# A change to a kernel

A Trainium2 kernel in raw Bass. Each change is traced through the code before it is run; then its result is given, and at the end why.

## The inputs

From the reference program:

~~~python
kernel_name = 'mk_gnn_preln_d1_gnn_r8_569a99'
_drawn_inputs = setup_inputs
def setup_inputs(seed: int=0):
    np.random.seed(seed)
    _w = jnp.asarray
    def _rec_inputs():
        import jax
        import jax.numpy as jnp
        _gk = jax.random.key(seed)
        x = -0.0001006 + 1 * jax.random.normal(jax.random.fold_in(_gk, 1), (6250, 96), jnp.float32)
        _s = jax.random.randint(jax.random.fold_in(_gk, 2), (50000,), 0, 6250, jnp.int32)
        _d = jax.random.randint(jax.random.fold_in(_gk, 3), (50000,), 0, 6250, jnp.int32)
        _loop = jnp.arange(6250, dtype=jnp.int32)
        src = jnp.concatenate([_s, _d, _loop])
        dst = jnp.concatenate([_d, _s, _loop])
        _o = jnp.argsort(dst, stable=True)
        src = src[_o]
        dst = dst[_o]
        edge_attr_96 = 5.93493e-05 + 1.00006 * jax.random.normal(jax.random.fold_in(_gk, 11), (106250, 96), jnp.float32)
        return (x, src, dst, edge_attr_96)
    x, src, dst, edge_attr_96 = _rec_inputs()
    def _L0_gnn_setup():
        import jax, jax.numpy as jnp
        import numpy as np
        N_NODES = 6250
        N_EDGES = 100000
        DIM = 96
        key = jax.random.key(seed)
        k = jax.random.split(key, 6)
        x = jax.random.normal(k[0], (N_NODES, DIM), dtype=jnp.float32)
        edge_index = jax.random.randint(k[1], (2, N_EDGES), 0, N_NODES, dtype=jnp.int64)
        edge_attr = jax.random.normal(k[2], (N_EDGES, DIM), dtype=jnp.float32)
        scale = 1.0 / np.sqrt(DIM)
        W1 = jax.random.normal(k[3], (DIM, DIM), dtype=jnp.float32) * scale
        b1 = jnp.zeros((DIM,), dtype=jnp.float32)
        W2 = jax.random.normal(k[4], (DIM, DIM), dtype=jnp.float32) * scale
        b2 = jnp.zeros((DIM,), dtype=jnp.float32)
        return {'x': x, 'edge_index': edge_index, 'edge_attr': edge_attr, 'W1': W1, 'b1': b1, 'W2': W2, 'b2': b2}
    _L0_gnn_all = _L0_gnn_setup()
    _L0_gnn_in = {k: v for k, v in _L0_gnn_all.items() if k in ('W1', 'b1', 'W2', 'b2')}
    del _L0_gnn_all
    return {'x': x, 'src': src, 'dst': dst, 'edge_attr_96': edge_attr_96, 'L0_gnn_W1': _L0_gnn_in['W1'], 'L0_gnn_b1': _L0_gnn_in['b1'], 'L0_gnn_W2': _L0_gnn_in['W2'], 'L0_gnn_b2': _L0_gnn_in['b2']}
def setup_inputs(seed=0):
    import zlib
    import numpy as np
    out = dict(_drawn_inputs(seed))
    spreads = {'L0_gnn_b1': (0.0, 0.8), 'L0_gnn_b2': (0.0, 0.793)}
    factors = {}
    for name, (base, spread) in spreads.items():
        noise = np.random.default_rng([zlib.crc32(name.encode()), seed]).standard_normal(out[name].shape)
        drawn = base * np.exp(spread * noise) if base else spread * noise
        out[name] = jnp.asarray(drawn.astype(out[name].dtype))
    for name, factor in factors.items():
        out[name] = (out[name] * factor).astype(out[name].dtype)
    return out
~~~

## The kernel

This version passes the check below. Lines that stand in the diff are not repeated here, as marked.

~~~python
from contextlib import ExitStack
import concourse.bass as bass
from concourse import mybir
F32 = mybir.dt.float32
I32 = mybir.dt.int32
ALU = mybir.AluOpType
ACT = mybir.ActivationFunctionType
AX = mybir.AxisListType
def gnn_kernel(nc, x, src, dst, edge_attr, W1, b1, W2, b2, out):
    N, D = x.shape
    E = src.shape[0]
    P = 128
    EPS = 1e-5
    EG = 10
    GE = EG * P
    NG = E // GE
    TE = E - NG * GE
# ... lines 18 to 23 stand in the diff
    NC = N // P
    NM = NC * P
    NT = N - NM
    NB = -(-N // WIN)
    QC = 4
    QN = NC // QC
# ... lines 30 to 36 stand in the diff
        def ps(name, shape):
            return ctx.enter_context(nc.psum_tensor(name, shape, F32))
        def sem(name):
            return ctx.enter_context(nc.semaphore(name))
        def sems(name):
            return [sem(f"{name}{s}") for s in range(NS)]
        h_rows = nc.dram_tensor("h_rows", (N, D), F32, kind="Internal").ap()
        h_rows_main = h_rows[0:NM, :].rearrange("(p c) d -> p (c d)", c=NC)
        xm = sb("xm", [P, NC * D])
        xt = sb("xt", [P, D])
        hm = sb("hm", [P, NC * D])
        ht = sb("ht", [P, D])
        stats = sb("stats", [P, NC + 1, 6])
        mean = sb("mean", [P, NC + 1])
        var = sb("var", [P, NC + 1])
        dif = sb("dif", [P, NC + 1])
        rstd = sb("rstd", [P, NC + 1])
        shift = sb("shift", [P, NC + 1])
        eps = sb("eps", [P, 1])
        sums = sb("sums", [D, N + WIN])
        w1 = sb("w1", [D, D])
        w2b = sb("w2b", [D + 1, D])
        b1c = sb("b1c", [D, 1])
# ... lines 60 to 75 stand in the diff
        tail_dstf = sb("tail_dstf", [1, TE])
        tail_rel = sb("tail_rel", [1, TE])
        tail_far = sb("tail_far", [1, TE])
        tail_relT = sb("tail_relT", [TE, 1])
        tail_base = sb("tail_base", [1, 1])
        tail_top = sb("tail_top", [1, 1])
        spans = sb("spans", [1, NG + 1])
        widest = sb("widest", [1, 1])
        outside = sb("outside", [1, 1], I32)
        bases = sb("bases", [1, NG + 1], I32)
        node_id = sb("node_id", [P, WIN])
        block_id = sb("block_id", [P, WIN])
# ... lines 88 to 93 stand in the diff
        y_ps = [ps(f"y_ps{k}", [P, 512]) for k in range(2)]
        edges_in = sem("edges_in")
        nodes_in = sem("nodes_in")
        weights_in = sem("weights_in")
        consts = sem("consts")
        zeroed = sem("zeroed")
        dve_prep = sem("dve_prep")
        xt_zeroed = sem("xt_zeroed")
        stats_done = sem("stats_done")
        var_done = sem("var_done")
        std_done = sem("std_done")
        scale_done = sem("scale_done")
        h_done = sem("h_done")
        h_stored = sem("h_stored")
        xh_done = sem("xh_done")
        rows_ready = sem("rows_ready")
        list_tr = sem("list_tr")
        list_copied = sem("list_copied")
        bases_tr = sem("bases_tr")
# ... lines 113 to 119 stand in the diff
        relu_done = sems("relu_done")
        picked = sems("picked")
        multiplied = sems("multiplied")
        added = sems("added")
# ... lines 124 to 136 stand in the diff
        sums_done = sem("sums_done")
        y1_ready = sem("y1_ready")
        act1_ready = sem("act1_ready")
        y2_ready = sem("y2_ready")
        out_ready = sem("out_ready")
        out_stored = sem("out_stored")
        LT = 5
        LB = EG // LT
        hcopy_steps = QN + 1
# ... lines 146 to 180 stand in the diff
                sp.wait_ge(out_ready, q * 2 + 2)
                sp.dma_start(out_main[:, bass.ds(q * SC, SC)], xm[:, bass.ds(q * SC, SC)]).then_inc(out_stored, 16)
            sp.wait_ge(out_ready, QN + 1)
            sp.dma_start(out[NM:N, :], out_t[0:NT, :]).then_inc(out_stored, 16)
            sp.wait_ge(out_stored, 16 * (QN // 2 + 1))
        @block.gpsimd
        def _(pool):
            nc.gpsimd.iota(node_id[:, :], pattern=[[1, WIN]], base=0, channel_multiplier=0,
                           allow_small_or_imprecise_dtypes=True).then_inc(consts, 1)
            nc.gpsimd.memset(ident[:, :], 0.0).then_inc(zeroed, 1)
# ... lines 191 to 227 stand in the diff
                    in_offset=bass.IndirectOffsetOnAxis(ap=tail_src[:, 0:1], axis=0),
# ... lines 229 to 236 stand in the diff
            nc.scalar.activation(rstd[:, :], var[:, :], ACT.Sqrt, bias=eps[:, 0:1]).then_inc(std_done, 1)
            act.wait_ge(scale_done, 1)
            with act.Fori(0, NC // 8) as i:
                for k in range(8):
                    c = i * 8 + k
                    nc.scalar.activation(hm[:, bass.ds(c * D, D)], xm[:, bass.ds(c * D, D)], ACT.Relu,
                                         bias=shift[:, bass.ds(c, 1)], scale=rstd[:, bass.ds(c, 1)],
# ... lines 244 to 259 stand in the diff
                nc.scalar.copy(smain[:, q * QC:(q + 1) * QC, :],
# ... lines 261 to 270 stand in the diff
            act.wait_ge(summed[PEELED], ROUNDS + 2)
            nc.scalar.activation(msg[PEELED][0:TE, 0:D], msg[PEELED][0:TE, 0:D], ACT.Relu
# ... lines 273 to 283 stand in the diff
                nc.scalar.activation(msg[0][0:TE, 0:D], msg[0][0:TE, 0:D], ACT.Relu).then_inc(f_relu, 1)
            act.wait_ge(weights_in, 64)
            with act.Fori(0, QN // 2) as q:
                for k in range(2):
                    act.wait_ge(y1_ready, q * 2 + k + 1)
                    nc.scalar.activation(act1[k][0:D, :], tr_ps[k][0:D, :], ACT.Relu, bias=b1c[:, 0:1]
                                         ).then_inc(act1_ready, 1)
            act.wait_ge(y1_ready, QN + 1)
            nc.scalar.activation(act1[0][0:D, 0:NT], tr_ps[0][0:D, 0:NT], ACT.Relu, bias=b1c[:, 0:1]
                                 ).then_inc(act1_ready, 1)
        @block.vector
        def _(dve):
            steps = [0]
            def then(ins):
                steps[0] += 1
                ins.then_inc(dve_prep, 1)
                dve.wait_ge(dve_prep, steps[0])
            nc.vector.memset(xt[:, :], 0.0).then_inc(xt_zeroed, 1)
            for s in range(NS):
                nc.vector.memset(hsrc[s][:, 0:1], 0.0).then_inc(summed[s], 1)
            nc.vector.memset(eps[:, :], EPS).then_inc(f_summed, 1)
# ... lines 305 to 312 stand in the diff
            nc.vector.tensor_reduce(tail_base[:, :], tail_dstf[:, :], AX.X, ALU.min)
            nc.vector.tensor_reduce(tail_top[:, :], tail_dstf[:, :], AX.X, ALU.max)
            then(nc.vector.tensor_reduce(top[:, :], dstf[:, :], AX.X, ALU.max))
            nc.vector.tensor_scalar(rel_row[:, :], dstf[:, :], base[:, 0:1], None, ALU.subtract)
            nc.vector.tensor_copy(bases[0:1, NG:NG + 1], tail_base[:, :])
# ... lines 318 to 323 stand in the diff
                    c = i * 8 + k
                    nc.vector.bn_stats(stats[:, bass.ds(c, 1), :].rearrange("p c s -> p (c s)"),
# ... lines 326 to 348 stand in the diff
            nc.vector.tensor_copy(bases[0:1, 0:NG], y_ps[0][0:1, 0:NG])
# ... lines 350 to 379 stand in the diff
                group(ROUNDS * NS + s, s, ROUNDS)
            s = PEELED
            dve.wait_ge(multiplied[s], ROUNDS)
            nc.vector.tensor_scalar(pick[s][0:TE, 0, :], node_id[0:TE, :], tail_relT[:, 0:1], None,
                                    ALU.is_equal).then_inc(picked[s], 1)
            dve.wait_ge(attr_in[s], 16 * (ROUNDS + 1))
            dve.wait_ge(gathered[s], 16 * EG * ROUNDS + 16)
            nc.vector.tensor_tensor(msg[s][0:TE, 0:D], msg[s][0:TE, 0:D], hsrc[s][0:TE, 0:D], ALU.add
                                    ).then_inc(summed[s], 1)
            first = dve.value_load(bases[0:1, NG:NG + 1], min_val=0, max_val=N - 1)
            dve.wait_ge(multiplied[s], ROUNDS + 1)
            dve.wait_ge(added[s - 1], ROUNDS + 1)
            nc.vector.tensor_tensor(sums[:, bass.ds(first, WIN)], sums[:, bass.ds(first, WIN)],
                                    win_ps[s][0:D, 0:WIN], ALU.add).then_inc(added[s], 1)
            dve.wait_ge(added[s], ROUNDS + 1)
            with dve.If(dve.value_load(outside[0:1, 0:1], min_val=0, max_val=1) == 1):
                nc.vector.tensor_scalar(far_row[:, :], rel_row[:, :], float(WIN), None, ALU.is_ge)
                nc.vector.tensor_scalar(tail_far[:, :], tail_rel[:, :], float(WIN), None, ALU.is_ge)
                nc.vector.tensor_scalar(dstf[:, :], dstf[:, :], 1.0, None, ALU.add)
                then(nc.vector.tensor_scalar(tail_dstf[:, :], tail_dstf[:, :], 1.0, None, ALU.add))
                nc.vector.tensor_tensor(far_row[:, :], far_row[:, :], dstf[:, :], ALU.mult)
                then(nc.vector.tensor_tensor(tail_far[:, :], tail_far[:, :], tail_dstf[:, :], ALU.mult))
# ... lines 402 to 407 stand in the diff
                                          tr_ps[k % 2][:, 0:LT * NG].rearrange("p (j g) -> p g j", j=LT)
                                          ).then_inc(far_copied, 1)
# ... lines 410 to 457 stand in the diff
                    cols = bass.ds((q * 2 + k) * QC * D, QC * D)
                    dve.wait_ge(y2_ready, q * 2 + k + 1)
                    nc.vector.scalar_tensor_tensor(xm[:, cols], y_ps[k][:, 0:QC * D], 0.0, xm[:, cols],
                                                   ALU.max, ALU.add).then_inc(out_ready, 1)
            dve.wait_ge(y2_ready, QN + 1)
            nc.vector.scalar_tensor_tensor(out_t[0:NT, :], y_ps[0][0:NT, 0:D], 0.0, xt[0:NT, :],
                                           ALU.max, ALU.add).then_inc(out_ready, 1)
# ... lines 465 to 484 stand in the diff
                    pe.wait_ge(h_copied, q - 1)
                for t in range(QC):
                    c = q * QC + t
                    last = nc.tensor.transpose(tr_ps[q % 2][0:D, t * P:(t + 1) * P], hm[:, c * D:(c + 1) * D],
                                               ident[:, :])
                last.then_inc(h_tr, 1)
            pe.wait_ge(h_copied, QN - 1)
# ... lines 492 to 504 stand in the diff
                window(s, ROUNDS)
            s = PEELED
            pe.wait_ge(picked[s], ROUNDS + 1)
            pe.wait_ge(added[s], ROUNDS)
            pe.wait_ge(relu_done[s], ROUNDS + 1)
            nc.tensor.matmul(win_ps[s][0:D, 0:WIN], msg[s][0:TE, 0:D], pick[s][0:TE, 0, :], start=True, stop=True
                             ).then_inc(multiplied[s], 1)
            pe.wait_ge(bases_ready, 1)
            with pe.If(pe.value_load(outside[0:1, 0:1], min_val=0, max_val=1) == 1):
                pe.wait_ge(far_rows, 1)
                rows = far_row[:, :].rearrange("g (p j) -> g j p", j=EG)
                for k in range(LB):
                    for t in range(LT):
                        last = nc.tensor.transpose(tr_ps[k % 2][:, t * NG:(t + 1) * NG], rows[:, k * LT + t, :],
# ... lines 519 to 530 stand in the diff
                        last.then_inc(f_multiplied, 1)
# ... lines 532 to 538 stand in the diff
            pe.wait_ge(sums_done, 1)
            smain = sums[:, 0:NM].rearrange("f (p c) -> f c p", c=NC)
            def second_layer(k, cols):
                for t in range(cols):
# ... lines 543 to 557 stand in the diff
            pe.wait_ge(out_ready, QN)
            nc.tensor.matmul(y_ps[0][0:NT, 0:D], act1[0][:, 0:NT], w2b[:, :], start=True, stop=True).then_inc(y2_ready, 1)
_INS = ["x", "src", "dst", "edge_attr_96", "L0_gnn_W1", "L0_gnn_b1", "L0_gnn_W2", "L0_gnn_b2"]
def kernel(**inputs):
    import numpy as _np
    import concourse.bacc as _bacc
    from concourse.bass_utils import run_bass_kernel_spmd as _run
    nc = _bacc.Bacc("TRN2", target_bir_lowering=False, num_devices=1)
    arrays, args = {}, []
    for name in _INS:
        a = _np.ascontiguousarray(inputs[name])
        arrays[name] = a
        args.append(nc.dram_tensor(name, a.shape, mybir.dt.from_np(a.dtype), kind="ExternalInput").ap())
    args.append(nc.dram_tensor("out", arrays["x"].shape, F32, kind="ExternalOutput").ap())
    gnn_kernel(nc, *args)
    r = _run(nc, [arrays], core_ids=[0])
    return r.results[0]["out"]
~~~

## The check

Each version is built for the chip and then run in the instruction-level simulator with its race detector on. The run must end, and the outputs must be finite and agree with the reference within bounds. A version can fail by a data race, a semaphore race, a deadlock, NaN or inf, wrong values, a read of memory that it has not written, or a refusal by the build. The simulator fills memory that was never written with NaN and refuses most reads of bytes that still belong to an earlier tile. The race detector takes semaphore waits and drains, with what follows from them, as order. Queue order serves between TensorE's matmuls and transposes, except in the row-tile case below; on another engine it does not order a compute instruction's write after an earlier compute instruction's read, whatever the distance. It also counts as data races, when nothing orders them, two engines on one PSUM bank and 32-partition quadrant, reads included; two matmuls from different row tiles of one tiling mode into one bank and quadrant; and two Pool instructions in which different Q7 cores both read or both write the same 16 partitions, the cores being counted from each operand's start partition. A wait on an engine's compute instruction covers its earlier compute instructions. Most reads of SBUF or PSUM bytes last written under another tensor's name are refused, padding included.

## Change 1, to the kernel above

~~~diff
--- before.py
+++ after.py
@@ -18,6 +18,7 @@
     assert 0 < TE <= P and NG <= P and TE <= EG
     WIN = 128
     NS = 3
+    FIRST = 0
     ROUNDS = (NG - 2) // NS
     PEELED = NG - ROUNDS * NS
     assert PEELED == 2
@@ -30,7 +31,8 @@
     e_main = edge_attr[0:NG * GE, :].rearrange("(r j) d -> r (j d)", j=EG)
     x_main = x[0:NM, :].rearrange("(p c) d -> p (c d)", c=NC)
     out_main = out[0:NM, :].rearrange("(p c) d -> p (c d)", c=NC)
-    row_i32 = lambda v: v[0:NG * GE].rearrange("(g e) -> g e", e=GE)
+    src_main = src[0:NG * GE].rearrange("(r j) -> r j", j=EG)
+    dst_main = dst[0:NG * GE].rearrange("(g e) -> g e", e=GE)
     with ExitStack() as ctx:
         def sb(name, shape, dt=F32):
             return ctx.enter_context(nc.sbuf_tensor(name, shape, dt))
@@ -60,16 +62,13 @@
         act1 = [sb(f"act1_{k}", [D + 1, QC * P]) for k in range(2)]
         out_t = sb("out_t", [P, D])
         ident = sb("ident", [P, P])
-        src_row = sb("src_row", [NG, GE], I32)
         dst_row = sb("dst_row", [NG, GE], I32)
-        srcf = sb("srcf", [NG, GE])
         dstf = sb("dstf", [NG, GE])
         rel_row = sb("rel_row", [NG, GE])
         far_row = sb("far_row", [NG, GE])
         base = sb("base", [NG, 1])
         top = sb("top", [NG, 1])
         span = sb("span", [NG, 1])
-        srcT = sb("srcT", [P, NG, EG])
         relT = sb("relT", [P, NG, EG])
         tail_src = sb("tail_src", [TE, 1], I32)
         tail_dst = sb("tail_dst", [1, TE], I32)
@@ -88,6 +87,12 @@
         idx = [sb(f"idx{s}", [P, EG], I32) for s in range(NS)]
         hsrc = [sb(f"hsrc{s}", [P, EG * D]) for s in range(NS)]
         msg = [sb(f"msg{s}", [P, EG * D]) for s in range(NS)]
+        e_stats = [sb(f"e_stats{s}", [P, EG, 6]) for s in range(NS)]
+        e_mean = [sb(f"e_mean{s}", [P, EG]) for s in range(NS)]
+        e_var = [sb(f"e_var{s}", [P, EG]) for s in range(NS)]
+        e_dif = [sb(f"e_dif{s}", [P, EG]) for s in range(NS)]
+        e_rstd = [sb(f"e_rstd{s}", [P, EG]) for s in range(NS)]
+        e_shift = [sb(f"e_shift{s}", [P, EG]) for s in range(NS)]
         pick = [sb(f"pick{s}", [P, EG, WIN]) for s in range(NS)]
         win_ps = [ps(f"win_ps{s}", [P, 512]) for s in range(NS)]
         tr_ps = [ps(f"tr_ps{k}", [P, 512]) for k in range(2)]
@@ -113,7 +118,12 @@
         bases_ready = sem("bases_ready")
         h_tr = sem("h_tr")
         h_copied = sem("h_copied")
-        staged = sems("staged")
+        idx_in = sems("idx_in")
+        e_stats_done = sems("e_stats_done")
+        e_var_done = sems("e_var_done")
+        e_std_done = sems("e_std_done")
+        e_scale_done = sems("e_scale_done")
+        e_h_done = sems("e_h_done")
         gathered = sems("gathered")
         attr_in = sems("attr_in")
         summed = sems("summed")
@@ -124,13 +134,12 @@
         far_rows = sem("far_rows")
         far_tr = sem("far_tr")
         far_copied = sem("far_copied")
-        f_staged = sem("f_staged")
+        f_idx_in = sem("f_idx_in")
         f_gathered = sem("f_gathered")
         f_attr_in = sem("f_attr_in")
         f_summed = sem("f_summed")
         f_relu = sem("f_relu")
         f_block = sem("f_block")
-        f_restarted = sem("f_restarted")
         f_picked = sem("f_picked")
         f_multiplied = sem("f_multiplied")
         f_added = sem("f_added")
@@ -146,35 +155,43 @@
         block = ctx.enter_context(nc.Block())
         @block.sync
         def _(sp):
+            def load_idx(g, s, rnd):
+                sp.wait_ge(summed[s], rnd + 1)
+                sp.dma_start(idx[s][:, :], src_main[bass.ds(g * P, P), :]).then_inc(idx_in[s], 16)
+            def load_attr(g, s, rnd):
+                if rnd is not FIRST:
+                    sp.wait_ge(multiplied[s], rnd)
+                sp.dma_start(msg[s][:, :], e_main[bass.ds(g * P, P), :]).then_inc(attr_in[s], 16)
+            load_idx(0, 0, FIRST)
             sp.dma_start(xm[:, :], x_main).then_inc(nodes_in, 16)
             sp.wait_ge(xt_zeroed, 1)
             sp.dma_start(xt[0:NT, :], x[NM:N, :]).then_inc(nodes_in, 16)
-            sp.dma_start(w1[:, :], W1[:, :]).then_inc(weights_in, 16)
-            sp.dma_start(w2b[0:D, :], W2[:, :]).then_inc(weights_in, 16)
-            sp.dma_start(w2b[D:D + 1, :], b2.rearrange("(o d) -> o d", o=1)).then_inc(weights_in, 16)
-            sp.dma_start(b1c[:, :], b1.rearrange("(d o) -> d o", o=1)).then_inc(weights_in, 16)
-            def load_attr(g, s, rnd):
-                sp.wait_ge(multiplied[s], rnd)
-                sp.dma_start(msg[s][:, :], e_main[bass.ds(g * P, P), :]).then_inc(attr_in[s], 16)
+            load_idx(1, 1, FIRST)
+            load_idx(2, 2, FIRST)
             for s in range(NS):
-                load_attr(s, s, 0)
+                load_attr(s, s, FIRST)
             sp.wait_ge(h_done, NC + 1)
             sp.dma_start(h_rows_main, hm[:, :]).then_inc(h_stored, 16)
             sp.dma_start(h_rows[NM:N, :], ht[0:NT, :]).then_inc(h_stored, 16)
             with sp.Fori(1, ROUNDS) as i:
                 for s in range(NS):
+                    load_idx(i * NS + s, s, i)
                     load_attr(i * NS + s, s, i)
             for s in range(PEELED):
+                load_idx(ROUNDS * NS + s, s, ROUNDS)
                 load_attr(ROUNDS * NS + s, s, ROUNDS)
             sp.wait_ge(multiplied[PEELED], ROUNDS)
             sp.dma_start(msg[PEELED][0:TE, 0:D], edge_attr[NG * GE:E, :]).then_inc(attr_in[PEELED], 16)
             sp.wait_ge(bases_ready, 1)
             with sp.If(sp.value_load(outside[0:1, 0:1], min_val=0, max_val=1) == 1):
                 sp.wait_ge(multiplied[0], ROUNDS + 1)
-                with sp.Fori(0, NG) as g:
-                    sp.wait_ge(f_added, g * NB)
-                    sp.dma_start(msg[0][:, :], e_main[bass.ds(g * P, P), :]).then_inc(f_attr_in, 16)
-                sp.wait_ge(f_added, NG * NB)
+                with sp.Fori(1, NG + 1) as nth:
+                    rows = bass.ds((nth - 1) * P, P)
+                    sp.wait_ge(f_summed, nth)
+                    sp.dma_start(idx[0][:, :], src_main[rows, :]).then_inc(f_idx_in, 16)
+                    sp.wait_ge(f_added, (nth - 1) * NB + 1)
+                    sp.dma_start(msg[0][:, :], e_main[rows, :]).then_inc(f_attr_in, 16)
+                sp.wait_ge(f_added, NG * NB + 1)
                 sp.dma_start(msg[0][0:TE, 0:D], edge_attr[NG * GE:E, :]).then_inc(f_attr_in, 16)
             SC = 2 * QC * D
             with sp.Fori(0, QN // 2) as q:
@@ -191,37 +208,39 @@
             pool.wait_ge(zeroed, 1)
             nc.gpsimd.affine_select(out=ident[:, :], in_=ident[:, :], compare_op=ALU.not_equal, fill=1.0,
                                     base=0, pattern=[[-1, P]], channel_multiplier=1).then_inc(consts, 1)
-            def gather(s, nth):
-                pool.wait_ge(h_stored, 32)
-                pool.wait_ge(staged[s], nth)
-                pool.wait_ge(summed[s], nth)
+            def gather(idx_s, hsrc_s, done):
                 for j in range(EG):
                     nc.gpsimd.indirect_dma_start(
-                        out=hsrc[s][:, j * D:(j + 1) * D], out_offset=None, in_=h_rows,
+                        out=hsrc_s[:, j * D:(j + 1) * D], out_offset=None, in_=h_rows,
+                        in_offset=bass.IndirectOffsetOnAxis(ap=idx_s[:, j:j + 1], axis=0),
+                    ).then_inc(done, 16)
+            for s in range(NS):
+                pool.wait_ge(idx_in[s], 16)
+                for j in range(EG):
+                    nc.gpsimd.indirect_dma_start(
+                        out=hsrc[s][:, j * D:(j + 1) * D], out_offset=None, in_=x,
                         in_offset=bass.IndirectOffsetOnAxis(ap=idx[s][:, j:j + 1], axis=0),
                     ).then_inc(gathered[s], 16)
-            with pool.Fori(1, ROUNDS + 1) as nth:
+            with pool.Fori(2 * 16, (ROUNDS + 1) * 16, 16) as arrived:
                 for s in range(NS):
-                    gather(s, nth)
+                    pool.wait_ge(h_stored, 32)
+                    pool.wait_ge(idx_in[s], arrived)
+                    gather(idx[s], hsrc[s], gathered[s])
             for s in range(PEELED):
-                gather(s, ROUNDS + 1)
+                pool.wait_ge(idx_in[s], (ROUNDS + 1) * 16)
+                gather(idx[s], hsrc[s], gathered[s])
             pool.wait_ge(summed[PEELED], ROUNDS + 1)
-            pool.wait_ge(edges_in, 64)
+            pool.wait_ge(edges_in, 48)
             nc.gpsimd.indirect_dma_start(
                 out=hsrc[PEELED][0:TE, 0:D], out_offset=None, in_=h_rows,
                 in_offset=bass.IndirectOffsetOnAxis(ap=tail_src[:, 0:1], axis=0),
             ).then_inc(gathered[PEELED], 16)
             pool.wait_ge(bases_ready, 1)
             with pool.If(pool.value_load(outside[0:1, 0:1], min_val=0, max_val=1) == 1):
-                with pool.Fori(1, NG + 1) as nth:
+                with pool.Fori(16, (NG + 1) * 16, 16) as arrived:
                     pool.wait_ge(h_stored, 32)
-                    pool.wait_ge(f_staged, nth)
-                    pool.wait_ge(f_summed, nth)
-                    for j in range(EG):
-                        nc.gpsimd.indirect_dma_start(
-                            out=hsrc[0][:, j * D:(j + 1) * D], out_offset=None, in_=h_rows,
-                            in_offset=bass.IndirectOffsetOnAxis(ap=idx[0][:, j:j + 1], axis=0),
-                        ).then_inc(f_gathered, 16)
+                    pool.wait_ge(f_idx_in, arrived)
+                    gather(idx[0], hsrc[0], f_gathered)
                 pool.wait_ge(f_summed, NG + 1)
                 nc.gpsimd.indirect_dma_start(
                     out=hsrc[0][0:TE, 0:D], out_offset=None, in_=h_rows,
@@ -229,8 +248,7 @@
                 ).then_inc(f_gathered, 16)
         @block.scalar
         def _(act):
-            act.dma_start(src_row[:, :], row_i32(src)).then_inc(edges_in, 16)
-            act.dma_start(dst_row[:, :], row_i32(dst)).then_inc(edges_in, 16)
+            act.dma_start(dst_row[:, :], dst_main).then_inc(edges_in, 16)
             act.dma_start(tail_src[:, :], src[NG * GE:E].rearrange("(e o) -> e o", o=1)).then_inc(edges_in, 16)
             act.dma_start(tail_dst[:, :], dst[NG * GE:E].rearrange("(o e) -> o e", o=1)).then_inc(edges_in, 16)
             act.wait_ge(var_done, 1)
@@ -244,16 +262,19 @@
                                          ).then_inc(h_done, 1)
             nc.scalar.activation(ht[0:NT, :], xt[0:NT, :], ACT.Relu, bias=shift[0:NT, NC:NC + 1],
                                  scale=rstd[0:NT, NC:NC + 1]).then_inc(h_done, 1)
-            def stage(g, s, rnd):
-                act.wait_ge(gathered[s], 16 * EG * rnd)
-                nc.scalar.copy(idx[s][:, :], srcT[:, bass.ds(g, 1), :].rearrange("p g j -> p (g j)")
-                               ).then_inc(staged[s], 1)
             def relu(s, rnd):
                 act.wait_ge(summed[s], rnd + 2)
                 nc.scalar.activation(msg[s][:, :], msg[s][:, :], ACT.Relu).then_inc(relu_done[s], 1)
-            act.wait_ge(list_copied, 2 * LB + 1)
-            stage(0, 0, 0)
-            stage(1, 1, 0)
+            def normalise_rows(s):
+                act.wait_ge(e_var_done[s], 1)
+                nc.scalar.activation(e_rstd[s][:, :], e_var[s][:, :], ACT.Sqrt, bias=eps[:, 0:1]
+                                     ).then_inc(e_std_done[s], 1)
+                act.wait_ge(e_scale_done[s], 1)
+                for j in range(EG):
+                    row = hsrc[s][:, j * D:(j + 1) * D]
+                    nc.scalar.activation(row, row, ACT.Relu, bias=e_shift[s][:, j:j + 1],
+                                         scale=e_rstd[s][:, j:j + 1]).then_inc(e_h_done[s], 1)
+            normalise_rows(0)
             smain = sums[:, 0:NM].rearrange("f (p c) -> f c p", c=NC)
             for q in range(QN):
                 act.wait_ge(h_tr, q + 1)
@@ -261,10 +282,12 @@
                                tr_ps[q % 2][0:D, 0:QC * P].rearrange("f (c p) -> f c p", c=QC)).then_inc(h_copied, 1)
             act.wait_ge(h_tr, QN + 1)
             nc.scalar.copy(sums[:, NM:N], tr_ps[QN % 2][0:D, 0:NT]).then_inc(h_copied, 1)
-            with act.Fori(0, ROUNDS) as i:
+            relu(0, FIRST)
+            for s in range(1, NS):
+                normalise_rows(s)
+                relu(s, FIRST)
+            with act.Fori(1, ROUNDS) as i:
                 for s in range(NS):
-                    ahead = s + 2
-                    stage(i * NS + ahead, ahead % NS, i + ahead // NS)
                     relu(s, i)
             for s in range(PEELED):
                 relu(s, ROUNDS)
@@ -273,11 +296,7 @@
                                  ).then_inc(relu_done[PEELED], 1)
             act.wait_ge(bases_ready, 1)
             with act.If(act.value_load(outside[0:1, 0:1], min_val=0, max_val=1) == 1):
-                act.wait_ge(gathered[0], 16 * EG * (ROUNDS + 1))
                 with act.Fori(0, NG) as g:
-                    act.wait_ge(f_gathered, 16 * EG * g)
-                    nc.scalar.copy(idx[0][:, :], srcT[:, bass.ds(g, 1), :].rearrange("p g j -> p (g j)")
-                                   ).then_inc(f_staged, 1)
                     act.wait_ge(f_summed, g + 2)
                     nc.scalar.activation(msg[0][:, :], msg[0][:, :], ACT.Relu).then_inc(f_relu, 1)
                 act.wait_ge(f_summed, NG + 2)
@@ -305,8 +324,7 @@
             nc.vector.memset(act1[0][D:D + 1, :], 1.0)
             nc.vector.memset(act1[1][D:D + 1, :], 1.0)
             nc.vector.memset(sums[:, N:N + WIN], 0.0)
-            dve.wait_ge(edges_in, 64)
-            nc.vector.tensor_copy(srcf[:, :], src_row[:, :]).then_inc(rows_ready, 1)
+            dve.wait_ge(edges_in, 48)
             nc.vector.tensor_copy(tail_dstf[:, :], tail_dst[:, :])
             then(nc.vector.tensor_copy(dstf[:, :], dst_row[:, :]))
             nc.vector.tensor_reduce(base[:, :], dstf[:, :], AX.X, ALU.min)
@@ -318,6 +336,19 @@
             nc.vector.tensor_tensor(spans[0:1, NG:NG + 1], tail_top[:, :], tail_base[:, :], ALU.subtract)
             nc.vector.tensor_scalar(tail_rel[:, :], tail_dstf[:, :], tail_base[:, 0:1], None, ALU.subtract)
             nc.vector.tensor_tensor(span[:, :], top[:, :], base[:, :], ALU.subtract).then_inc(rows_ready, 1)
+            def row_variance(stats, mean, dif, var, done):
+                mean_e, ssq_e, mean_o, ssq_o = (stats[:, :, k] for k in (1, 2, 4, 5))
+                nc.vector.tensor_tensor(mean[:, :], mean_e, mean_o, ALU.add)
+                nc.vector.tensor_tensor(dif[:, :], mean_e, mean_o, ALU.subtract)
+                then(nc.vector.tensor_tensor(var[:, :], ssq_e, ssq_o, ALU.add))
+                nc.vector.tensor_scalar(mean[:, :], mean[:, :], 0.5, None, ALU.mult)
+                nc.vector.tensor_scalar(var[:, :], var[:, :], 1.0 / D, None, ALU.mult)
+                then(nc.vector.scalar_tensor_tensor(dif[:, :], dif[:, :], 0.25, dif[:, :], ALU.mult, ALU.mult))
+                nc.vector.tensor_tensor(var[:, :], var[:, :], dif[:, :], ALU.add).then_inc(done, 1)
+            def row_scale(mean, rstd, shift, done):
+                then(nc.vector.reciprocal(rstd[:, :], rstd[:, :]))
+                nc.vector.scalar_tensor_tensor(shift[:, :], mean[:, :], -1.0, rstd[:, :], ALU.mult, ALU.mult
+                                               ).then_inc(done, 1)
             dve.wait_ge(nodes_in, 32)
             with dve.Fori(0, NC // 8) as i:
                 for k in range(8):
@@ -326,23 +357,12 @@
                                        xm[:, bass.ds(c * D, D)]).then_inc(stats_done, 1)
             nc.vector.bn_stats(stats[:, NC, :], xt[:, :]).then_inc(stats_done, 1)
             dve.wait_ge(stats_done, NC + 1)
-            mean_e, ssq_e, mean_o, ssq_o = (stats[:, :, k] for k in (1, 2, 4, 5))
-            nc.vector.tensor_tensor(mean[:, :], mean_e, mean_o, ALU.add)
-            nc.vector.tensor_tensor(dif[:, :], mean_e, mean_o, ALU.subtract)
-            then(nc.vector.tensor_tensor(var[:, :], ssq_e, ssq_o, ALU.add))
-            nc.vector.tensor_scalar(mean[:, :], mean[:, :], 0.5, None, ALU.mult)
-            nc.vector.tensor_scalar(var[:, :], var[:, :], 1.0 / D, None, ALU.mult)
-            then(nc.vector.scalar_tensor_tensor(dif[:, :], dif[:, :], 0.25, dif[:, :], ALU.mult, ALU.mult))
-            nc.vector.tensor_tensor(var[:, :], var[:, :], dif[:, :], ALU.add).then_inc(var_done, 1)
+            row_variance(stats, mean, dif, var, var_done)
             dve.wait_ge(std_done, 1)
-            then(nc.vector.reciprocal(rstd[:, :], rstd[:, :]))
-            nc.vector.scalar_tensor_tensor(shift[:, :], mean[:, :], -1.0, rstd[:, :], ALU.mult, ALU.mult
-                                           ).then_inc(scale_done, 1)
-            for k in range(2 * LB):
+            row_scale(mean, rstd, shift, scale_done)
+            for k in range(LB):
                 dve.wait_ge(list_tr, k + 1)
-                lst = srcT if k < LB else relT
-                j0 = (k % LB) * LT
-                nc.vector.tensor_copy(lst[:, :, j0:j0 + LT],
+                nc.vector.tensor_copy(relT[:, :, k * LT:(k + 1) * LT],
                                       tr_ps[k % 2][:, 0:LT * NG].rearrange("p (j g) -> p g j", j=LT)
                                       ).then_inc(list_copied, 1)
             dve.wait_ge(bases_tr, 1)
@@ -350,30 +370,48 @@
             nc.vector.tensor_copy(spans[0:1, 0:NG], y_ps[0][0:1, P:P + NG])
             then(nc.vector.tensor_copy(tail_relT[:, :], y_ps[0][0:TE, 2 * P:2 * P + 1]))
             then(nc.vector.tensor_reduce(widest[:, :], spans[:, :], AX.X, ALU.max))
-            then(nc.vector.tensor_scalar(outside[:, :], widest[:, :], float(WIN), None, ALU.is_ge))
-            nc.vector.tensor_copy(block_id[:, :], node_id[:, :]).then_inc(bases_ready, 1)
-            nc.vector.memset(dif[:, :], 0.0).then_inc(list_copied, 1)
-            dve.wait_ge(h_done, NC + 1)
-            nc.vector.tensor_tensor(xm[:, :], xm[:, :], hm[:, :], ALU.add)
-            nc.vector.tensor_tensor(xt[0:NT, :], xt[0:NT, :], ht[0:NT, :], ALU.add).then_inc(xh_done, 1)
+            nc.vector.tensor_scalar(outside[:, :], widest[:, :], float(WIN), None, ALU.is_ge).then_inc(bases_ready, 1)
+            def row_moments(s):
+                dve.wait_ge(gathered[s], 16 * EG)
+                for j in range(EG):
+                    nc.vector.bn_stats(e_stats[s][:, j, :], hsrc[s][:, j * D:(j + 1) * D]).then_inc(e_stats_done[s], 1)
+                dve.wait_ge(e_stats_done[s], EG)
+                row_variance(e_stats[s], e_mean[s], e_dif[s], e_var[s], e_var_done[s])
+                dve.wait_ge(e_std_done[s], 1)
+                row_scale(e_mean[s], e_rstd[s], e_shift[s], e_scale_done[s])
             dve.wait_ge(consts, 2)
-            dve.wait_ge(h_copied, hcopy_steps)
+            dve.wait_ge(list_copied, LB)
             dve.wait_ge(bases_ready, 1)
             def group(g, s, rnd):
-                dve.wait_ge(multiplied[s], rnd)
+                if rnd is not FIRST:
+                    dve.wait_ge(multiplied[s], rnd)
                 nc.vector.tensor_tensor(
                     pick[s][:, :, :], node_id[:, :].unsqueeze(1).broadcast_to([P, EG, WIN]),
                     relT[:, bass.ds(g, 1), :].rearrange("p g j -> p (g j)").unsqueeze(2).broadcast_to([P, EG, WIN]),
                     ALU.is_equal).then_inc(picked[s], 1)
                 dve.wait_ge(attr_in[s], 16 * (rnd + 1))
-                dve.wait_ge(gathered[s], 16 * EG * (rnd + 1))
+                if rnd is FIRST:
+                    row_moments(s)
+                    dve.wait_ge(e_h_done[s], EG)
+                else:
+                    dve.wait_ge(gathered[s], 16 * EG * (rnd + 1))
                 nc.vector.tensor_tensor(msg[s][:, :], msg[s][:, :], hsrc[s][:, :], ALU.add).then_inc(summed[s], 1)
                 first = dve.value_load(bases[0:1, bass.ds(g, 1)], min_val=0, max_val=N - 1)
                 dve.wait_ge(multiplied[s], rnd + 1)
-                dve.wait_ge(added[s - 1], rnd + 1 if s else rnd)
+                if s > 0:
+                    dve.wait_ge(added[s - 1], rnd + 1)
+                elif rnd is not FIRST:
+                    dve.wait_ge(added[NS - 1], rnd)
+                else:
+                    dve.wait_ge(h_copied, hcopy_steps)
                 nc.vector.tensor_tensor(sums[:, bass.ds(first, WIN)], sums[:, bass.ds(first, WIN)],
                                         win_ps[s][0:D, 0:WIN], ALU.add).then_inc(added[s], 1)
-            with dve.Fori(0, ROUNDS) as i:
+            for s in range(NS):
+                group(s, s, FIRST)
+            dve.wait_ge(h_done, NC + 1)
+            nc.vector.tensor_tensor(xm[:, :], xm[:, :], hm[:, :], ALU.add)
+            nc.vector.tensor_tensor(xt[0:NT, :], xt[0:NT, :], ht[0:NT, :], ALU.add).then_inc(xh_done, 1)
+            with dve.Fori(1, ROUNDS) as i:
                 for s in range(NS):
                     group(i * NS + s, s, i)
             for s in range(PEELED):
@@ -402,6 +440,8 @@
                 nc.vector.tensor_scalar(far_row[:, :], far_row[:, :], -1.0, None, ALU.add)
                 nc.vector.tensor_scalar(tail_far[:, :], tail_far[:, :], -1.0, None, ALU.add
                                         ).then_inc(far_rows, 1)
+                nc.vector.tensor_copy(block_id[:, :], node_id[:, :]).then_inc(f_block, 1)
+                nc.vector.memset(eps[:, :], EPS).then_inc(f_added, 1)
                 for k in range(LB):
                     dve.wait_ge(far_tr, k + 1)
                     nc.vector.tensor_copy(relT[:, :, k * LT:(k + 1) * LT],
@@ -410,48 +450,43 @@
                 dve.wait_ge(far_tr, LB + 1)
                 nc.vector.tensor_copy(tail_relT[:, :], y_ps[0][0:TE, 0:1]).then_inc(far_copied, 1)
                 dve.wait_ge(far_copied, LB + 1)
-                def add_block(g, w, parts, pattern):
-                    done = g * NB + w
-                    dve.wait_ge(f_multiplied, done)
-                    dve.wait_ge(f_block, done)
-                    pattern(done)
-                    dve.wait_ge(f_picked, done + 1)
+                def restart(nth):
+                    dve.wait_ge(f_block, (nth - 1) * (NB + 1) + 1)
+                    nc.vector.tensor_copy(block_id[:, :], node_id[:, :]).then_inc(f_block, 1)
+                def add_block(nth, w, whole):
+                    dve.wait_ge(f_block, (nth - 1) * (NB + 1) + w + 2)
+                    if whole:
+                        nc.vector.tensor_tensor(
+                            pick[0][:, :, :], block_id[:, :].unsqueeze(1).broadcast_to([P, EG, WIN]),
+                            relT[:, bass.ds(nth - 1, 1), :].rearrange("p g j -> p (g j)").unsqueeze(2)
+                            .broadcast_to([P, EG, WIN]), ALU.is_equal).then_inc(f_picked, 1)
+                    else:
+                        nc.vector.tensor_scalar(pick[0][0:TE, 0, :], block_id[0:TE, :], tail_relT[:, 0:1], None,
+                                                ALU.is_equal).then_inc(f_picked, 1)
+                    done = (nth - 1) * NB + w + 1
+                    dve.wait_ge(f_picked, done)
                     nc.vector.tensor_scalar(block_id[:, :], block_id[:, :], float(WIN), None, ALU.add
                                             ).then_inc(f_block, 1)
-                    dve.wait_ge(f_multiplied, done + 1)
+                    dve.wait_ge(f_multiplied, done)
                     dve.wait_ge(f_added, done)
                     nc.vector.tensor_tensor(sums[:, bass.ds(w * WIN, WIN)], sums[:, bass.ds(w * WIN, WIN)],
                                             win_ps[0][0:D, 0:WIN], ALU.add).then_inc(f_added, 1)
                 with dve.Fori(1, NG + 1) as nth:
-                    g = nth - 1
                     dve.wait_ge(f_attr_in, 16 * nth)
                     dve.wait_ge(f_gathered, 16 * EG * nth)
                     nc.vector.tensor_tensor(msg[0][:, :], msg[0][:, :], hsrc[0][:, :], ALU.add).then_inc(f_summed, 1)
-                    dve.wait_ge(f_block, g * NB)
-                    nc.vector.tensor_copy(block_id[:, :], node_id[:, :]).then_inc(f_restarted, 1)
-                    dve.wait_ge(far_rows, 1)
-                    dve.wait_ge(f_restarted, nth)
+                    restart(nth)
                     with dve.Fori(0, NB) as w:
-                        def whole(done):
-                            nc.vector.tensor_tensor(
-                                pick[0][:, :, :], block_id[:, :].unsqueeze(1).broadcast_to([P, EG, WIN]),
-                                relT[:, bass.ds(g, 1), :].rearrange("p g j -> p (g j)").unsqueeze(2)
-                                .broadcast_to([P, EG, WIN]), ALU.is_equal).then_inc(f_picked, 1)
-                        add_block(g, w, P, whole)
+                        add_block(nth, w, True)
                 dve.wait_ge(f_attr_in, 16 * (NG + 1))
                 dve.wait_ge(f_gathered, 16 * EG * NG + 16)
                 nc.vector.tensor_tensor(msg[0][0:TE, 0:D], msg[0][0:TE, 0:D], hsrc[0][0:TE, 0:D], ALU.add
                                         ).then_inc(f_summed, 1)
-                dve.wait_ge(f_block, NG * NB)
-                nc.vector.tensor_copy(block_id[:, :], node_id[:, :]).then_inc(f_restarted, 1)
-                dve.wait_ge(f_restarted, NG + 1)
+                restart(NG + 1)
                 with dve.Fori(0, NB) as w:
-                    def short(done):
-                        nc.vector.tensor_scalar(pick[0][0:TE, 0, :], block_id[0:TE, :], tail_relT[:, 0:1], None,
-                                                ALU.is_equal).then_inc(f_picked, 1)
-                    add_block(NG, w, TE, short)
-                dve.wait_ge(f_added, (NG + 1) * NB)
-            nc.vector.memset(dif[:, :], 0.0).then_inc(sums_done, 1)
+                    add_block(NG + 1, w, False)
+                dve.wait_ge(f_added, (NG + 1) * NB + 1)
+            nc.vector.memset(e_dif[0][:, :], 0.0).then_inc(sums_done, 1)
             dve.wait_ge(xh_done, 1)
             with dve.Fori(0, QN // 2) as q:
                 for k in range(2):
@@ -465,20 +500,18 @@
         @block.tensor
         def _(pe):
             pe.wait_ge(consts, 2)
-            pe.wait_ge(rows_ready, 2)
-            for k in range(2 * LB):
-                if k >= 2:
-                    pe.wait_ge(list_copied, k - 1)
-                rows = (srcf if k < LB else rel_row)[:, :].rearrange("g (p j) -> g j p", j=EG)
+            pe.wait_ge(rows_ready, 1)
+            rows = rel_row[:, :].rearrange("g (p j) -> g j p", j=EG)
+            for k in range(LB):
                 for t in range(LT):
-                    last = nc.tensor.transpose(tr_ps[k % 2][:, t * NG:(t + 1) * NG],
-                                               rows[:, (k % LB) * LT + t, :], ident[0:NG, 0:NG])
+                    last = nc.tensor.transpose(tr_ps[k % 2][:, t * NG:(t + 1) * NG], rows[:, k * LT + t, :],
+                                               ident[0:NG, 0:NG])
                 last.then_inc(list_tr, 1)
             nc.tensor.transpose(y_ps[0][0:1, 0:NG], base[:, 0:1], ident[0:NG, 0:NG])
             nc.tensor.transpose(y_ps[0][0:1, P:P + NG], span[:, 0:1], ident[0:NG, 0:NG])
             nc.tensor.transpose(y_ps[0][0:TE, 2 * P:2 * P + 1], tail_rel[:, :], ident[0:1, 0:1]
                                 ).then_inc(bases_tr, 1)
-            pe.wait_ge(list_copied, 2 * LB)
+            pe.wait_ge(list_copied, LB)
             pe.wait_ge(h_done, NC + 1)
             for q in range(QN):
                 if q >= 2:
@@ -492,13 +525,16 @@
             nc.tensor.transpose(tr_ps[QN % 2][0:D, 0:NT], ht[0:NT, :], ident[0:NT, 0:NT]).then_inc(h_tr, 1)
             def window(s, rnd):
                 pe.wait_ge(picked[s], rnd + 1)
-                pe.wait_ge(added[s], rnd)
+                if rnd is not FIRST:
+                    pe.wait_ge(added[s], rnd)
                 pe.wait_ge(relu_done[s], rnd + 1)
                 for j in range(EG):
                     last = nc.tensor.matmul(win_ps[s][0:D, 0:WIN], msg[s][:, j * D:(j + 1) * D], pick[s][:, j, :],
                                             start=(j == 0), stop=(j == EG - 1))
                 last.then_inc(multiplied[s], 1)
-            with pe.Fori(0, ROUNDS) as i:
+            for s in range(NS):
+                window(s, FIRST)
+            with pe.Fori(1, ROUNDS) as i:
                 for s in range(NS):
                     window(s, i)
             for s in range(PEELED):
@@ -519,12 +555,13 @@
                                                    ident[0:NG, 0:NG])
                     last.then_inc(far_tr, 1)
                 nc.tensor.transpose(y_ps[0][0:TE, 0:1], tail_far[:, :], ident[0:1, 0:1]).then_inc(far_tr, 1)
+                pe.wait_ge(far_copied, LB + 1)
                 with pe.Fori(1, NG + 1) as nth:
                     pe.wait_ge(far_rows, 1)
                     pe.wait_ge(f_relu, nth)
                     with pe.Fori(0, NB) as w:
                         pe.wait_ge(f_picked, (nth - 1) * NB + w + 1)
-                        pe.wait_ge(f_added, (nth - 1) * NB + w)
+                        pe.wait_ge(f_added, (nth - 1) * NB + w + 1)
                         for j in range(EG):
                             last = nc.tensor.matmul(win_ps[0][0:D, 0:WIN], msg[0][:, j * D:(j + 1) * D],
                                                     pick[0][:, j, :], start=(j == 0), stop=(j == EG - 1))
@@ -532,7 +569,7 @@
                 pe.wait_ge(f_relu, NG + 1)
                 with pe.Fori(0, NB) as w:
                     pe.wait_ge(f_picked, NG * NB + w + 1)
-                    pe.wait_ge(f_added, NG * NB + w)
+                    pe.wait_ge(f_added, NG * NB + w + 1)
                     nc.tensor.matmul(win_ps[0][0:D, 0:WIN], msg[0][0:TE, 0:D], pick[0][0:TE, 0, :],
                                      start=True, stop=True).then_inc(f_multiplied, 1)
             pe.wait_ge(weights_in, 64)
@@ -543,15 +580,20 @@
                     last = nc.tensor.matmul(y_ps[k][:, t * D:(t + 1) * D], act1[k][:, t * P:(t + 1) * P],
                                             w2b[:, :], start=True, stop=True)
                 last.then_inc(y2_ready, 1)
-            with pe.Fori(0, QN // 2) as q:
+            def layers(q):
                 for k in range(2):
-                    pe.wait_ge(act1_ready, q * 2)
+                    if q is not FIRST:
+                        pe.wait_ge(act1_ready, q * 2)
                     nc.tensor.matmul(tr_ps[k][0:D, :], w1[:, :], smain[:, bass.ds((q * 2 + k) * QC, QC), :],
                                      start=True, stop=True).then_inc(y1_ready, 1)
                 for k in range(2):
                     pe.wait_ge(act1_ready, q * 2 + k + 1)
-                    pe.wait_ge(out_ready, q * 2)
+                    if q is not FIRST:
+                        pe.wait_ge(out_ready, q * 2)
                     second_layer(k, QC)
+            layers(FIRST)
+            with pe.Fori(1, QN // 2) as q:
+                layers(q)
             pe.wait_ge(act1_ready, QN)
             nc.tensor.matmul(tr_ps[0][0:D, 0:NT], w1[:, :], sums[:, NM:N], start=True, stop=True).then_inc(y1_ready, 1)
             pe.wait_ge(act1_ready, QN + 1)
~~~

### Trace

1. Hunks in the diff's order.
 - Constants: `FIRST = 0`. Views: `src_main` ([NG*P, EG] rows) and `dst_main` replace `row_i32`.
 - Buffers: `src_row`, `srcf` and `srcT` go. `e_stats`, `e_mean`, `e_var`, `e_dif`, `e_rstd` and `e_shift` come, three of each.
 - Semaphores: `staged`, `f_staged` and `f_restarted` go. `idx_in`, `e_stats_done`, `e_var_done`, `e_std_done`, `e_scale_done`, `e_h_done` and `f_idx_in` come.
 - Sync: `load_idx` is added, `load_attr` changes, the four weight DMAs (`w1`, two parts of `w2b`, `b1c`) are deleted, and the far loop is rewritten.
 - Pool: the first-round gather reads `x`, later rounds read `h_rows`, and `edges_in` is 48.
 - Scalar: one load and `stage` go; `normalise_rows` and a peeled first round come.
 - Vector: helpers `row_variance`, `row_scale` and `row_moments`; relT-only copies; the peeled round; `xm += hm` moved after it; the far path re-counted.
 - Tensor: half the list transposes, a peeled window, `layers(FIRST)` peeled, far counts up by one.

2. Sizes. E = 106250 and GE = 1280 give NG = 83, TE = 10, ROUNDS = 81 // 3 = 27 and PEELED = 2. N = 6250 gives NC = 48, NT = 106, QN = 12. LT = 5 and LB = 2. Removed SBUF per partition is 5120 + 5120 + 3320 bytes. Added is 3 * (240 + 5 * 40) = 1320 bytes. Space shrinks.

3. Do the index loads order themselves against their readers? `load_idx(0, 0, FIRST)` waits `summed[0] >= 1`, given by the hsrc memset. Pool waits `idx_in[0] >= 16`, then issues ten gathers into hsrc[0], giving `gathered[0] = 160`.
 - Round 1: sync waits `summed[s] >= 2`, which the first add gives. That add follows `e_h_done`, hence `gathered`, hence the end of the reads of idx.
 - Pool's `arrived` runs 32, 48, ..., 432, which is 26 trips for rounds 1 to 26. The peeled gathers want 448 = 28 * 16 for s = 0 and 1.
 - Each index DMA on a slot starts only after its predecessor landed, so no count is shared in flight. The hsrc overwrite follows `summed` through `idx_in`.

4. Removed loads of edges: `dst_row`, `tail_src` and `tail_dst` give 48 to `edges_in`, and both waits ask for 48. `rows_ready` now has one increment, on `span`, and TensorE waits 1. `rel_row`, `base` and `tail_rel` are earlier Vector instructions, covered by that wait.

5. List transposes: two chunks use tr_ps[0] and tr_ps[1], each 5 * 83 = 415 columns, under 512. Vector copies each to relT and gives `list_copied = 2`. TensorE waits 2 before it reuses these banks for h. Vector waits 2 before it reads relT. `bases_ready` now sits on `outside`, after the `bases` and `tail_relT` copies.

6. Could the first round lock up? Vector group 0 waits `attr_in[0] >= 16` and `gathered[0] >= 160`. The first comes from a load that sync issues before its `h_done` wait, the second from Pool's gathers, which wait only for an index load that sync also issues before it.
 - `row_moments(0)` writes ten statistics and waits `e_stats_done[0] >= 10`. `row_variance` uses `then` between its dependent stages, then raises `e_var_done[0]`.
 - Scalar has finished h, so `normalise_rows(0)` takes that and raises `e_std_done[0]`. Vector's `row_scale` raises `e_scale_done[0]`, and ten ReLUs raise `e_h_done[0]` to 10.
 - Vector adds, so `summed[0] = 2`. Scalar then copies the 13 h chunks and runs `relu(0, FIRST)`. TensorE's `window(0, FIRST)` gives `multiplied[0] = 1`. Vector waits `h_copied >= 13` before its first sums update. Slots 1 and 2 repeat this without a backward wait.
 - `eps` was written before `var_done`, so its use as a bias is ordered.

7. Middle trip, i = 13, s = 0: Vector waits `multiplied[0] >= 13`, `attr_in >= 224` and `gathered >= 2240`, then `added[2] >= 13`. The peeled round counts one for each, so these match. Tail: `summed[2]` is 1 + 27 = 28 = ROUNDS + 1, and `gathered[2]` reaches 4320 + 16.

8. Moved `xm += hm`: Vector waits `h_done >= 49`, so Scalar's reads of xm are over. Sync's h_rows store reads hm only, and the later writes go to xm. That move is ordered.

9. Far path: sorted edges put about 17 per node, so 1280 edges span roughly 75 nodes against WIN = 128, and `outside` should be 0. The restart count, f_block = (nth-1)*(NB+1)+1, is consistent with one initial copy, one restart and NB additions per group. The initial `f_added` increment explains the raised waits.

10. Removed weight DMAs: who now raises `weights_in`? Previously sync had four loads, each `.then_inc(weights_in, 16)`, total 64. The waits survive: Scalar's `act.wait_ge(weights_in, 64)` before its layer loop and TensorE's `pe.wait_ge(weights_in, 64)` before `sums_done`. The omitted regions all stand in the diff, so each queue is visible in full. The new sync list is index, xm, xt, index, index, attributes, h_rows, further indices and attributes, outputs. Scalar's own DMAs are the three edge loads. Pool issues only gathers. No added line names `weights_in`, `W1`, `W2`, `b1` or `b2` as a DMA source.

11. Consequence followed: after its last `relu_done[2]` and the skipped branch, Scalar stops at `weights_in >= 64` with the value 0. TensorE stops at the same value after its peeled windows, so `y1_ready` and `y2_ready` stay 0. Vector raises `sums_done`, then waits `y2_ready >= 1` for ever. Sync waits `out_ready >= 2` and never issues an output. Unwritten `w1` and `w2b` are never read, since the waits stand in front of them.

12. Weighing: the edge and node phases show no fault that would be met before this point. The missing weight loads leave two waits with no increment at all, on every schedule. The forecast is a hang at the start of the two dense layers.

Verdict before the run: it deadlocks (chance of passing: 3 in 100).

### Result

The version deadlocked.

~~~text
DeadlockException: Deadlock detected!
simulate(): machine quiescent with 5 timeline(s) still parked — deadlock:
  The program has branches, so an instruction said to be still to come may never run.
  Core 0: ACT is stuck at I-800 (RegisterMove, just before kernel.py:308): weights_in (Sem102) is 0 and must be >= 64. Nothing found on this core adds to it.
  Core 0: PE is stuck at I-1741 (EventSemaphore, just before kernel.py:587): weights_in (Sem102) is 0 and must be >= 64. Nothing found on this core adds to it.
  Core 0: DVE is stuck at I-1895 (FusedRegOps, just before kernel.py:495): y2_ready (Sem175) is 0 and must be >= 1. PE I-1748 (Matmult, kernel.py:580) would add 1, but comes 6 instructions after I-1741, where PE is stuck; 4 more instructions would add to it.
  Core 0: SP is stuck at I-1829 (FusedRegOps, just before kernel.py:199): out_ready (Sem176) is 0 and must be >= 2. DVE I-1454 (TensorScalarPtr, kernel.py:495) would add 1, but comes 1 instruction after I-1895, where DVE is stuck; 2 more instructions would add to it.
  Core 0: PL is stuck at I-1815 (EventSemaphore, just after kernel.py:245): barrier_Pool_Activation_PE_DVE_SP_gather (Sem96) is 0 and must be >= 4. DVE I-1810 (Drain, just after kernel.py:498) would add 1, but comes 9 instructions after I-1895, where DVE is stuck; 3 more instructions would add to it.
~~~

## Trying a fix

Step 10 found it: the deleted `weights_in` loads leave ACT and PE facing 0 against 64, and DVE and SP starve behind them as step 11 traces. A repair must supply four increments of 16; sync, before its `h_done` wait, depends on neither parked engine.

~~~diff
--- before.py
+++ after.py
@@ -169,4 +169,8 @@
             load_idx(1, 1, FIRST)
             load_idx(2, 2, FIRST)
+            sp.dma_start(w1[:, :], W1[:, :]).then_inc(weights_in, 16)
+            sp.dma_start(w2b[0:D, :], W2[:, :]).then_inc(weights_in, 16)
+            sp.dma_start(w2b[D:D + 1, :], b2.rearrange("(o d) -> o d", o=1)).then_inc(weights_in, 16)
+            sp.dma_start(b1c[:, :], b1.rearrange("(d o) -> d o", o=1)).then_inc(weights_in, 16)
             for s in range(NS):
                 load_attr(s, s, FIRST)
~~~

Four loads of 16 make exactly the 64 that ACT and PE await, and they fill `w1`, all of `w2b` and `b1c` once, with no earlier reader. No buffer or semaphore is added. The risk is what the hang hid: the peeled `layers(FIRST)` and the output values. `sums_done` covers the last sums update and the earlier reads of `y_ps`, and the `act1_ready` and `out_ready` counts match, so a pass is likely. Chance of passing: 90 in 100.

The patched version passed the check.

The pass confirms that four increments of 16 release ACT and PE, and that the peeled `layers(FIRST)` and the outputs hold in the simulator; the patched version was not run on a chip. The patch cures the fault: the weights are loaded again and the waits keep their purpose. It adds no wait and gives up no other part of the change. Scalar's queue, beside its edge loads, would also serve.

## Why change 1 failed

A wait for a count needs producers that reach it. The rule rests on the code's own `wait_ge` and `then_inc` lines. Before the change, sync's four weight loads after the `xt` load supplied the whole count and filled the buffers.

A chip would hang too: the semaphore has no producer in the code, and the Trainium skill's page on debugging hangs lists an unsatisfiable set of semaphore waits as a cause of hangs.

The trace in hindsight. The forecast was right. Step 10 decided it by looking in every queue for whoever raises `weights_in` and finding nobody, and step 11 followed the stall to ACT, PE, DVE and SP. PL at the closing barrier was not mentioned and is only a consequence. Step 8 says that the store to `h_rows` reads `hm` only, but sync also stores `ht` there, and the moved adds write `xt` as well as `xm`; its conclusion holds, because those adds only read `hm` and `ht`.

The hang gave no verdict on the values computed before it; the patched version's pass does, for the path that the inputs take. Step 9 rested on an estimate of about 75 nodes per group for `outside` being 0. Neither printed result shows which branch was taken, so that estimate and the far path's counts are not confirmed separately.

To carry over. When a change deletes instructions, list every deleted `then_inc`, search all engines for waits on that semaphore that remain, and check that the increments left still reach their counts. Check also that each buffer a deleted DMA filled, if it is still read, has a writer.
